# A change to a kernel

A Trainium2 kernel in raw Bass. Each change is traced through the code before it is run; then its result is given, and at the end why.

## The inputs

From the reference program:

~~~python
kernel_name = 'mk_dlrm_tower_d1_rec_r8_f91a1b'
~~~

The reference program's inputs, by name, type and shape:

~~~text
dense_ctx: float32 [2048, 16]
ids: int32 [2048, 39]
tbl_0: float32 [1000, 16]
tbl_1: float32 [1000, 16]
tbl_2: float32 [125000, 16]
tbl_3: float32 [12500, 16]
tbl_4: float32 [12500, 16]
tbl_5: float32 [1000, 16]
tbl_6: float32 [125000, 16]
tbl_7: float32 [12500, 16]
tbl_8: float32 [125000, 16]
tbl_9: float32 [12500, 16]
tbl_10: float32 [1000, 16]
tbl_11: float32 [1250, 16]
tbl_12: float32 [125000, 16]
tbl_13: float32 [125000, 16]
tbl_14: float32 [1000, 16]
tbl_15: float32 [12500, 16]
tbl_16: float32 [125000, 16]
tbl_17: float32 [1000, 16]
tbl_18: float32 [1250, 16]
tbl_19: float32 [1250, 16]
tbl_20: float32 [125000, 16]
tbl_21: float32 [125000, 16]
tbl_22: float32 [12500, 16]
tbl_23: float32 [12500, 16]
tbl_24: float32 [1000, 16]
tbl_25: float32 [1000, 16]
tbl_26: float32 [125000, 16]
tbl_27: float32 [1250, 16]
tbl_28: float32 [125000, 16]
tbl_29: float32 [125000, 16]
tbl_30: float32 [12500, 16]
tbl_31: float32 [12500, 16]
tbl_32: float32 [1000, 16]
tbl_33: float32 [125000, 16]
tbl_34: float32 [1000, 16]
tbl_35: float32 [125000, 16]
tbl_36: float32 [12500, 16]
tbl_37: float32 [1000, 16]
tbl_38: float32 [12500, 16]
W_top1: float32 [272, 512]
b_top1: float32 [512]
W_top2: float32 [512, 256]
b_top2: float32 [256]
W_top3: float32 [256, 1]
L0_rec_W0: float32 [128, 1521]
L0_rec_W1: float32 [128, 4992]
~~~

## The kernel

This version passes the check below.

~~~python
import numpy as np
import concourse.bass as bass
from concourse import mybir
from contextlib import ExitStack
F = 39
D = 16
B = 2048
H = 128
SHIFTS = (F + 1) // 2
PER_TILE = 3
KT = -(-SHIFTS // PER_TILE)
ROWS = PER_TILE * F
TB = 128
TILES = B // TB
CB = 32
COLS = CB * D
CPT = TB // CB
TPI = 2
CPI = CPT * TPI
NB = TB * TPI
ITERS = B // NB
Q = COLS // 128
QB = CB // Q
FO = F + 1
ET = 4
DPB = D // ET
H1, H2 = 512, 256
M1, M2 = H1 // 128, H2 // 128
ET_STEPS = ((2, 4), (2, 5), (2, 6), (3, 0))
MLP1_STEPS = ((6, 0), (6, 1), (6, 2), (6, 4), (6, 5), (6, 6))
MLP2_STEPS = ((7, 1), (7, 2), (7, 3), (7, 4))
MLP3_STEP = (7, 6)
LO_RING = 2
RING = 4
REPS = KT + 1
REP_BANKS = 3
LAYER1 = ((0, 2, 1, 1, 1, 1, 1),) + 3 * ((2, 1, 1, 1, 1, 1, 1),) + ((2, 2, 1, 1, 1, 1, 0),)
def after(engine, semaphore, value):
    if isinstance(value, int) and value <= 0:
        return
    engine.wait_ge(semaphore, value)
def rows_of(k):
    return min(PER_TILE, SHIFTS - k * PER_TILE) * F
def fields_at(c, k):
    if not 1 <= c <= len(LAYER1):
        return range(0)
    first = sum(map(sum, LAYER1[:c - 1])) + sum(LAYER1[c - 1][:k])
    return range(first, first + LAYER1[c - 1][k])
def rep_bank(c, item):
    n = c * REPS + item
    return n % REP_BANKS if n + 1 < CPI * REPS else (n - 2) % REP_BANKS
def rep_before(c, item):
    bank, back = rep_bank(c, item), 0
    while True:
        item -= 1
        if item < 0:
            item, c, back = KT, (c - 1) % CPI, back + 1
        if rep_bank(c, item) == bank:
            return back, item
def chunk_after(it, c):
    return (it, c + 1) if c + 1 < CPI else (it + 1, 0)
def chunk_before(it, c):
    return (it, c - 1) if c else (it - 1, CPI - 1)
def cin_tower(nc, dense_t, ids, tables, w_top1, b_top1, w_top2, b_top2, w_top3, w0, w1,
              select, identity, out):
    f32, f32r, i32 = mybir.dt.float32, mybir.dt.float32r, mybir.dt.int32
    ALU = mybir.AluOpType
    ACT = mybir.ActivationFunctionType
    ctx = ExitStack()
    with ctx:
        def sb(name, shape, dt=f32):
            return ctx.enter_context(nc.sbuf_tensor(name, shape, dt))
        def ps(name, shape, dt=f32):
            return ctx.enter_context(nc.psum_tensor(name, shape, dt))
        def sem(name):
            return ctx.enter_context(nc.semaphore(name))
        SELECTED = ROWS + SHIFTS * F + 2 * FO
        select_r = sb("select_r", [2 * F, SELECTED], f32r)
        ident = sb("ident", [128, 128])
        w0_hi = sb("w0_hi", [ROWS, KT, H], f32r)
        w0_lo = sb("w0_lo", [ROWS, KT, H], f32r)
        w1T = sb("w1T", [H, F, H])
        wt1_cin = sb("wt1_cin", [128, 2, H1])
        wt1_dense = sb("wt1_dense", [D, H1])
        wt2 = sb("wt2", [128, M1, H2])
        wt3 = sb("wt3", [128, M2])
        bias1 = sb("bias1", [128, M1])
        bias2 = sb("bias2", [128, M2])
        ids_sb = [sb(f"ids_sb{n}", [128, F], i32) for n in range(2)]
        e_rows = [sb(f"e_rows{n}", [128, F * D]) for n in range(2)]
        e_parts = sb("e_parts", [128, D, 2, F])
        eT = [sb(f"eT{n}", [2 * F, TB, D], f32r) for n in range(2)]
        e3 = [sb(f"e3_{n}", [ROWS, COLS]) for n in range(2)]
        products = sb("products", [ROWS, RING, COLS])
        product_hi = sb("product_hi", [ROWS, RING, COLS], f32r)
        product_lo = sb("product_lo", [ROWS, LO_RING, COLS], f32r)
        x1 = sb("x1", [H, COLS])
        x1T_hi = sb("x1T_hi", [128, Q, H], f32r)
        x1T_lo = sb("x1T_lo", [128, Q, H], f32r)
        e_cols = sb("e_cols", [128, Q, 2, FO], f32r)
        e_diag = [sb(f"e_diag{n}", [128, QB, Q, 2, FO], f32r) for n in range(2)]
        G = sb("G", [H, FO, 2 * NB])
        staging = G[:, :, :].rearrange("p f b -> p (f b)")
        w0_both = staging[0:ROWS, 0:2 * KT * H].rearrange("p (a k h) -> p a k h", a=2, k=KT)
        w0_sum = w0_both[:, 0, :, :]
        select_f = staging[0:2 * F, 2 * KT * H:2 * KT * H + SELECTED]
        z2 = sb("z2", [H, NB])
        dense_now = sb("dense_now", [D, NB])
        h1 = sb("h1", [128, M1, NB])
        h2 = sb("h2", [128, M2, NB])
        y = sb("y", [1, NB])
        rep_ps = [ps(f"rep_ps{n}", [128, COLS]) for n in range(REP_BANKS)]
        x1_ps = ps("x1_ps", [H, COLS])
        aux_ps = ps("aux_ps", [128, 512])
        g_ps = [ps(f"g_ps{n}", [128, QB * FO]) for n in range(2)]
        mlp_ps = ps("mlp_ps", [128, 2, NB])
        consts_loaded = sem("consts_loaded")
        w0_loaded = sem("w0_loaded")
        w1_loaded = sem("w1_loaded")
        dense_loaded = sem("dense_loaded")
        mlp_loaded = sem("mlp_loaded")
        select_ready = sem("select_ready")
        w0_step = sem("w0_step")
        w0_split = sem("w0_split")
        ids_loaded = [sem(f"ids_loaded{n}") for n in range(2)]
        gathered = [sem(f"gathered{n}") for n in range(2)]
        tiles_begun = sem("tiles_begun")
        e_hi_ready = sem("e_hi_ready")
        split_done = sem("split_done")
        eT_in_ps = sem("eT_in_ps")
        eT_ready = sem("eT_ready")
        e3_in_ps = sem("e3_in_ps")
        e3_ready = sem("e3_ready")
        rep_in_ps = sem("rep_in_ps")
        product_ready = sem("product_ready")
        hi_ready = sem("hi_ready")
        lo_ready = sem("lo_ready")
        contracted = sem("contracted")
        x1_ready = sem("x1_ready")
        e_in_ps = sem("e_in_ps")
        e_cols_ready = sem("e_cols_ready")
        e_diag_ready = sem("e_diag_ready")
        x1T_in_ps = sem("x1T_in_ps")
        x1T_hi_ready = sem("x1T_hi_ready")
        x1T_lo_ready = sem("x1T_lo_ready")
        g_in_ps = sem("g_in_ps")
        e_diag_free = sem("e_diag_free")
        g_ready = sem("g_ready")
        z2_in_ps = sem("z2_in_ps")
        z2_ready = sem("z2_ready")
        h1_in_ps = sem("h1_in_ps")
        h1_ready = sem("h1_ready")
        h2_in_ps = sem("h2_in_ps")
        h2_ready = sem("h2_ready")
        y_in_ps = sem("y_in_ps")
        y_ready = sem("y_ready")
        y_stored = sem("y_stored")
        block = ctx.enter_context(nc.Block())
        @block.sync
        def _(sp):
            for slot in range(TPI):
                sp.dma_start(ids_sb[slot][:, :], ids[slot * TB:(slot + 1) * TB, :]).then_inc(ids_loaded[slot], 16)
            sp.dma_start(ident[:, :], identity).then_inc(consts_loaded, 16)
            sp.dma_start(select_f, select).then_inc(consts_loaded, 16)
            sp.dma_start(w0_both, w0).then_inc(w0_loaded, 16)
            sp.dma_start(w1T[:, :, :], w1).then_inc(w1_loaded, 16)
            sp.dma_start(wt1_cin[:, :, :], w_top1[0:2 * H, :].rearrange("(k p) n -> p k n", p=128)).then_inc(mlp_loaded, 16)
            sp.dma_start(wt1_dense[:, :], w_top1[2 * H:2 * H + D, :]).then_inc(mlp_loaded, 16)
            sp.dma_start(wt2[:, :, :], w_top2.rearrange("(k p) n -> p k n", p=128)).then_inc(mlp_loaded, 16)
            sp.dma_start(wt3[:, :], w_top3).then_inc(mlp_loaded, 16)
            sp.dma_start(bias1[:, :], b_top1).then_inc(mlp_loaded, 16)
            sp.dma_start(bias2[:, :], b_top2).then_inc(mlp_loaded, 16)
            def spread(it, c):
                g = it * CPI + c
                sp.wait_ge(e_cols_ready, g + 1)
                sp.wait_ge(e_diag_free, g + 1)
                for b in range(QB):
                    sp.dma_start(e_diag[c % 2][b * D:(b + 1) * D, b, :, :, :].rearrange("p q a f -> p (q a f)").bitcast(f32),
                                 e_cols[b * D:(b + 1) * D, :, :, :].rearrange("p q a f -> p (q a f)").bitcast(f32)).then_inc(e_diag_ready, 16)
            def load_dense(it):
                after(sp, h1_in_ps, 2 * it)
                sp.dma_start(dense_now[:, :], dense_t[:, bass.ds(it * NB, NB)]).then_inc(dense_loaded, 16)
            def store_y(it):
                sp.wait_ge(y_ready, it + 1)
                sp.dma_start(out.rearrange("b o -> o b")[:, bass.ds(it * NB, NB)], y[:, :]).then_inc(y_stored, 16)
            def body(it, first=False, final=False):
                for c in range(CPI):
                    spread(it, c)
                    if c == 2 and not first:
                        load_dense(it - 1)
                    if c % CPT == 0 and not final:
                        slot = c // CPT
                        sp.wait_ge(gathered[slot], (it + 1) * (16 * F))
                        sp.dma_start(ids_sb[slot][:, :], ids[bass.ds((it + 1) * NB + slot * TB, TB), :]).then_inc(ids_loaded[slot], 16)
                if not first:
                    store_y(it - 1)
            body(0, first=True)
            with sp.Fori(1, ITERS - 1) as it:
                body(it)
            body(ITERS - 1, final=True)
            load_dense(ITERS - 1)
            store_y(ITERS - 1)
            sp.wait_ge(y_stored, 16 * ITERS)
        @block.gpsimd
        def _(pool):
            def body(it):
                for slot in range(TPI):
                    pool.wait_ge(ids_loaded[slot], it * 16 + 16)
                    after(pool, split_done, (it - 1) * TPI + slot + 1)
                    pool.sem_inc(tiles_begun, 1)
                    for f in range(F):
                        nc.gpsimd.indirect_dma_start(
                            out=e_rows[slot][:, f * D:(f + 1) * D], out_offset=None, in_=tables[f],
                            in_offset=bass.IndirectOffsetOnAxis(ap=ids_sb[slot][:, f:f + 1], axis=0),
                        ).then_inc(gathered[slot], 16)
            body(0)
            with pool.Fori(1, ITERS) as it:
                body(it)
        @block.tensor
        def _(pe):
            def columns(c):
                return eT[c // CPT][:, :, :].rearrange("r b d -> r (b d)")[:, c % CPT * COLS:(c % CPT + 1) * COLS]
            def transpose_e(t, n):
                pe.wait_ge(split_done, t + 1)
                after(pe, eT_ready, t * ET + n)
                for m in range(DPB):
                    last = nc.tensor.transpose(aux_ps[0:2 * F, m * TB:(m + 1) * TB],
                                               e_parts[:, n * DPB + m, :, :].rearrange("b q f -> b (q f)"), ident[:, :])
                last.then_inc(eT_in_ps, 1)
            def replicate(it, c, item):
                g = it * CPI + c
                if item == 0 and c % CPT == 0:
                    pe.wait_ge(eT_ready, (it * TPI + c // CPT + 1) * ET)
                back, before = rep_before(c, item)
                if before == 0:
                    after(pe, e3_ready, g - back + 1)
                else:
                    after(pe, product_ready, (g - back) * KT + before)
                bank = rep_ps[rep_bank(c, item)]
                if item == 0:
                    nc.tensor.matmul(bank[0:ROWS, :], select_r[:, 0:ROWS], columns(c), start=True, stop=True).then_inc(e3_in_ps, 1)
                else:
                    rows, at = rows_of(item - 1), item * ROWS
                    nc.tensor.matmul(bank[0:rows, :], select_r[:, at:at + rows], columns(c), start=True, stop=True).then_inc(rep_in_ps, 1)
            def contract(it, c, k):
                g = it * CPI + c
                if k == 0:
                    after(pe, x1_ready, g)
                pe.wait_ge(hi_ready, g * KT + k + 1)
                rows, slot = rows_of(k), (c * KT + k) % RING
                nc.tensor.matmul(x1_ps[:, :], w0_hi[0:rows, k, :], product_hi[0:rows, slot, :], start=(k == 0), stop=False)
                nc.tensor.matmul(x1_ps[:, :], w0_lo[0:rows, k, :], product_hi[0:rows, slot, :], start=False, stop=False)
                pe.wait_ge(lo_ready, g * KT + k + 1)
                last = nc.tensor.matmul(x1_ps[:, :], w0_hi[0:rows, k, :], product_lo[0:rows, (c * KT + k) % LO_RING, :],
                                        start=False, stop=(k == KT - 1))
                last.then_inc(contracted, 1)
            def spread_e(it, c):
                after(pe, x1T_lo_ready, it * CPI + c)
                for q in range(Q):
                    last = nc.tensor.matmul(aux_ps[:, q * 2 * FO:(q + 1) * 2 * FO], columns(c)[:, q * 128:(q + 1) * 128],
                                            select_r[:, ROWS + SHIFTS * F:SELECTED], start=True, stop=True)
                last.then_inc(e_in_ps, 1)
            def transpose_x1(it, c, final=False):
                g = it * CPI + c
                pe.wait_ge(x1_ready, g + 1)
                pe.wait_ge(e_cols_ready, g + 1)
                if (c % CPT, 0) == (2, 0) and not final:
                    pe.wait_ge(eT_ready, (it * TPI + c // CPT + 2) * ET)
                for q in range(Q):
                    last = nc.tensor.transpose(aux_ps[:, q * 128:(q + 1) * 128], x1[:, q * 128:(q + 1) * 128], ident[:, :])
                last.then_inc(x1T_in_ps, 1)
            def make_g(it, c, q):
                g = it * CPI + c
                if q == 0:
                    pe.wait_ge(x1T_hi_ready, g + 1)
                    pe.wait_ge(x1T_lo_ready, g + 1)
                    pe.wait_ge(e_diag_ready, (g + 1) * (16 * QB))
                after(pe, g_ready, Q * g + q - 1)
                for n, (x, part) in enumerate(((x1T_hi, 0), (x1T_hi, 1), (x1T_lo, 0))):
                    last = nc.tensor.matmul(g_ps[q % 2][:, :], x[:, q, :], e_diag[c % 2][:, :, q, part, :],
                                            start=(n == 0), stop=(n == 2))
                last.then_inc(e_diag_free if q == Q - 1 else g_in_ps, 1)
            def layer1(it, fields):
                for j in fields:
                    if j == 0:
                        pe.wait_ge(g_ready, Q * CPI * (it + 1))
                        after(pe, y_ready, it)
                    last = nc.tensor.matmul(mlp_ps[:, 0, :], w1T[:, j, :], G[:, j, bass.ds(it % 2 * NB, NB)],
                                            start=(j == 0), stop=(j == F - 1))
                    if j == F - 1:
                        last.then_inc(z2_in_ps, 1)
            def mlp1(it, third):
                if third == 0:
                    pe.wait_ge(z2_ready, it + 1)
                    pe.wait_ge(dense_loaded, 16 * (it + 1))
                if third == 3:
                    pe.wait_ge(h1_ready, it * M1 + 2)
                operands = ((wt1_cin[:, 0, :], G[:, F, bass.ds(it % 2 * NB, NB)]), (wt1_dense[:, :], dense_now[:, :]),
                            (wt1_cin[:, 1, :], z2[:, :]))
                for n in (2 * third, 2 * third + 1):
                    m, part = n // 3, n % 3
                    weights, x = operands[part]
                    last = nc.tensor.matmul(mlp_ps[:, m % 2, :], weights[:, m * 128:(m + 1) * 128], x,
                                            start=(part == 0), stop=(part == 2))
                if third % 3 == 2:
                    last.then_inc(h1_in_ps, 1)
            def mlp2(it, quarter):
                if quarter == 0:
                    pe.wait_ge(h1_ready, (it + 1) * M1)
                for n in (2 * quarter, 2 * quarter + 1):
                    m, k = n // M1, n % M1
                    last = nc.tensor.matmul(mlp_ps[:, m, :], wt2[:, k, m * 128:(m + 1) * 128], h1[:, k, :],
                                            start=(k == 0), stop=(k == M1 - 1))
                if quarter == 3:
                    last.then_inc(h2_in_ps, 1)
            def mlp3(it):
                pe.wait_ge(h2_ready, (it + 1) * M2)
                for k in range(M2):
                    last = nc.tensor.matmul(mlp_ps[0:1, 0, :], wt3[:, k:k + 1], h2[:, k, :], start=(k == 0), stop=(k == M2 - 1))
                last.then_inc(y_in_ps, 1)
            def chunk(it, c, first=False, final=False):
                has_last = not (first and c == 0)
                has_next = not (final and c == CPI - 1)
                next_tile = it * TPI + c // CPT + 1
                makes_eT = not (final and c >= CPT)
                last = chunk_before(it, c)
                for k in range(KT):
                    for item in ((k + 5, k + 6) if k == KT - 1 else (k + 5,)):
                        if item < REPS:
                            replicate(it, c, item)
                        elif has_next:
                            replicate(*chunk_after(it, c), item - REPS)
                    if makes_eT and (c % CPT, k) in ET_STEPS:
                        if (c % CPT, k) == ET_STEPS[0]:
                            pe.wait_ge(e_cols_ready, it * CPI + c + 1)
                        transpose_e(next_tile, ET_STEPS.index((c % CPT, k)))
                    if has_last:
                        if k == 1:
                            transpose_x1(*last, final and c >= CPT)
                        if k >= KT - Q:
                            make_g(*last, k - (KT - Q))
                    if k == 3:
                        spread_e(it, c)
                    if not first:
                        layer1(it - 1, fields_at(c, k))
                        if (c, k) in MLP1_STEPS:
                            mlp1(it - 1, MLP1_STEPS.index((c, k)))
                        if (c, k) in MLP2_STEPS:
                            mlp2(it - 1, MLP2_STEPS.index((c, k)))
                        if (c, k) == MLP3_STEP:
                            mlp3(it - 1)
                    contract(it, c, k)
            pe.wait_ge(consts_loaded, 32)
            for n in range(ET):
                transpose_e(0, n)
            pe.wait_ge(select_ready, 1)
            pe.wait_ge(w0_split, 2)
            for item in range(5):
                replicate(0, 0, item)
            for c in range(CPI):
                chunk(0, c, first=True)
            pe.wait_ge(w1_loaded, 16)
            pe.wait_ge(mlp_loaded, 6 * 16)
            with pe.Fori(1, ITERS - 1) as it:
                for c in range(CPI):
                    chunk(it, c)
            end = ITERS - 1
            for c in range(CPI):
                chunk(end, c, final=True)
            transpose_x1(end, CPI - 1)
            for q in range(Q):
                make_g(end, CPI - 1, q)
            layer1(end, range(F))
            for n in range(len(MLP1_STEPS)):
                mlp1(end, n)
            for n in range(len(MLP2_STEPS)):
                mlp2(end, n)
            mlp3(end)
        @block.scalar
        def _(act):
            def copy_eT(slot, t, n):
                act.wait_ge(eT_in_ps, t * ET + n + 1)
                nc.scalar.copy(eT[slot][:, :, n * DPB:(n + 1) * DPB].rearrange("r b d -> r d b"),
                               aux_ps[0:2 * F, :].rearrange("r (d b) -> r d b", b=TB)).then_inc(eT_ready, 1)
            def copy_e3(it, c):
                act.wait_ge(e3_in_ps, it * CPI + c + 1)
                nc.scalar.copy(e3[c % 2][:, :], rep_ps[rep_bank(c, 0)][0:ROWS, :]).then_inc(e3_ready, 1)
            def round_product(it, c, k):
                g = it * CPI + c
                act.wait_ge(product_ready, g * KT + k + 1)
                after(act, contracted, g * KT + k + 1 - RING)
                n, rows = c * KT + k, rows_of(k)
                nc.scalar.copy(product_hi[0:rows, n % RING, :], products[0:rows, n % RING, :]).then_inc(hi_ready, 1)
            def copy_x1(it, c):
                act.wait_ge(contracted, (it * CPI + c + 1) * KT)
                nc.scalar.copy(x1[:, :], x1_ps[:, :]).then_inc(x1_ready, 1)
            def round_x1T(it, c):
                act.wait_ge(x1T_in_ps, it * CPI + c + 1)
                nc.scalar.copy(x1T_hi[:, :, :].rearrange("p q i -> p (q i)"), aux_ps[:, :]).then_inc(x1T_hi_ready, 1)
            def copy_g(it, c, q):
                if q == Q - 1:
                    act.wait_ge(e_diag_free, it * CPI + c + 3)
                else:
                    act.wait_ge(g_in_ps, (it * CPI + c) * (Q - 1) + q + 1)
                nc.scalar.copy(G[:, :, bass.ds(it % 2 * NB + c * CB + q * QB, QB)].rearrange("i f b -> i b f"),
                               g_ps[q % 2][:, :].rearrange("i (b f) -> i b f", f=FO)).then_inc(g_ready, 1)
            def copy_z2(it):
                act.wait_ge(z2_in_ps, it + 1)
                nc.scalar.copy(z2[:, :], mlp_ps[:, 0, :]).then_inc(z2_ready, 1)
            def relu1(it, pair):
                act.wait_ge(h1_in_ps, it * 2 + pair + 1)
                for m in (2 * pair, 2 * pair + 1):
                    nc.scalar.activation(h1[:, m, :], mlp_ps[:, m % 2, :], ACT.Relu, bias=bias1[:, m:m + 1]).then_inc(h1_ready, 1)
            def relu2(it):
                act.wait_ge(h2_in_ps, it + 1)
                for m in range(M2):
                    nc.scalar.activation(h2[:, m, :], mlp_ps[:, m, :], ACT.Relu, bias=bias2[:, m:m + 1]).then_inc(h2_ready, 1)
            def copy_y(it):
                act.wait_ge(y_in_ps, it + 1)
                after(act, y_stored, 16 * it)
                nc.scalar.copy(y[:, :], mlp_ps[0:1, 0, :]).then_inc(y_ready, 1)
            def chunk(it, c, first=False, final=False):
                has_last = not (first and c == 0)
                has_next = not (final and c == CPI - 1)
                next_tile = it * TPI + c // CPT + 1
                makes_eT = not (final and c >= CPT)
                last = chunk_before(it, c)
                for k in range(KT):
                    if k + 1 < KT:
                        round_product(it, c, k + 1)
                    elif has_next:
                        round_product(*chunk_after(it, c), 0)
                    if k == 0 and has_last:
                        copy_x1(*last)
                    if k == KT - 4 and has_next:
                        copy_e3(*chunk_after(it, c))
                    c1, k1 = (c, k - 1) if k else (c - 1, KT - 1)
                    if makes_eT and (c % CPT, k) in ET_STEPS:
                        copy_eT((c // CPT + 1) % TPI, next_tile, ET_STEPS.index((c % CPT, k)))
                    if k > KT - Q and has_last:
                        copy_g(*last, k1 - (KT - Q))
                    if k == 0 and not (first and c <= 1):
                        copy_g(*chunk_before(*last), Q - 1)
                    if not first and c1 >= 0:
                        if len(fields_at(c1, k1)) and fields_at(c1, k1)[-1] == F - 1:
                            copy_z2(it - 1)
                        if (c1, k1) in MLP1_STEPS[2::3]:
                            relu1(it - 1, MLP1_STEPS[2::3].index((c1, k1)))
                        if (c1, k1) == MLP2_STEPS[-1]:
                            relu2(it - 1)
                    if k == 1 and has_last:
                        round_x1T(*last)
                    if (c, k) == MLP3_STEP and not first:
                        copy_y(it - 1)
            for n in range(ET):
                copy_eT(0, 0, n)
            act.wait_ge(mlp_loaded, 6 * 16)
            copy_e3(0, 0)
            round_product(0, 0, 0)
            for c in range(CPI):
                chunk(0, c, first=True)
            with act.Fori(1, ITERS - 1) as it:
                for c in range(CPI):
                    chunk(it, c)
            end = ITERS - 1
            for c in range(CPI):
                chunk(end, c, final=True)
            copy_x1(end, CPI - 1)
            copy_g(end, CPI - 2, Q - 1)
            round_x1T(end, CPI - 1)
            for q in range(Q):
                copy_g(end, CPI - 1, q)
            copy_z2(end)
            for pair in range(M1 // 2):
                relu1(end, pair)
            relu2(end)
            copy_y(end)
        @block.vector
        def _(dve):
            dve.wait_ge(consts_loaded, 32)
            nc.vector.tensor_copy(select_r[:, :], select_f).then_inc(select_ready, 1)
            for n in range(2):
                nc.vector.memset(e_diag[n][:, :, :, :, :].bitcast(f32), 0.0).then_inc(e_diag_free, 1)
            nc.vector.memset(e_cols[:, :, 0, F].bitcast(f32), 1.0)
            nc.vector.memset(e_cols[:, :, 1, F].bitcast(f32), 0.0)
            dve.wait_ge(w0_loaded, 16)
            nc.vector.memset(w0_both[0:F, 1, 0, :], 0.0).then_inc(w0_step, 1)
            dve.wait_ge(w0_step, 1)
            nc.vector.tensor_tensor(w0_sum, w0_sum, w0_both[:, 1, :, :], ALU.add).then_inc(w0_step, 1)
            dve.wait_ge(w0_step, 2)
            nc.vector.tensor_copy(w0_hi[:, :, :], w0_sum).then_inc(w0_split, 1)
            dve.wait_ge(w0_split, 1)
            nc.vector.tensor_tensor(w0_lo[:, :, :], w0_sum, w0_hi[:, :, :].bitcast(f32), ALU.subtract).then_inc(w0_split, 1)
            def split_hi(t, it, slot):
                dve.wait_ge(gathered[slot], (it + 1) * (16 * F))
                after(dve, eT_in_ps, ET * t)
                nc.vector.tensor_copy(e_parts[:, :, 0, :].bitcast(f32r),
                                      e_rows[slot][:, :].rearrange("b (f d) -> b d f", d=D)).then_inc(e_hi_ready, 1)
            def split_lo(t, slot):
                dve.wait_ge(e_hi_ready, t + 1)
                nc.vector.tensor_tensor(e_parts[:, :, 1, :], e_rows[slot][:, :].rearrange("b (f d) -> b d f", d=D),
                                        e_parts[:, :, 0, :], ALU.subtract).then_inc(split_done, 1)
            def multiply(it, c, k):
                g = it * CPI + c
                n, rows = c * KT + k, rows_of(k)
                if k == 0:
                    dve.wait_ge(e3_ready, g + 1)
                dve.wait_ge(rep_in_ps, g * KT + k + 1)
                nc.vector.tensor_tensor(products[0:rows, n % RING, :], rep_ps[rep_bank(c, k + 1)][0:rows, :],
                                        e3[c % 2][0:rows, :], ALU.mult).then_inc(product_ready, 1)
            def lower_part(it, c, k):
                g = it * CPI + c
                n, rows = c * KT + k, rows_of(k)
                dve.wait_ge(hi_ready, g * KT + k + 1)
                after(dve, contracted, g * KT + k + 1 - LO_RING)
                nc.vector.tensor_tensor(product_lo[0:rows, n % LO_RING, :], products[0:rows, n % RING, :],
                                        product_hi[0:rows, n % RING, :].bitcast(f32), ALU.subtract).then_inc(lo_ready, 1)
            def copy_e(it, c):
                g = it * CPI + c
                dve.wait_ge(e_in_ps, g + 1)
                after(dve, e_diag_ready, g * (16 * QB))
                nc.vector.tensor_copy(e_cols[:, :, :, 0:F], aux_ps[:, 0:Q * 2 * FO].rearrange("p (q a f) -> p q a f", a=2, f=FO)[:, :, :, 0:F]).then_inc(e_cols_ready, 1)
            def lower_x1T(it, c):
                dve.wait_ge(x1T_hi_ready, it * CPI + c + 1)
                nc.vector.tensor_tensor(x1T_lo[:, :, :].rearrange("p q i -> p (q i)"), aux_ps[:, :],
                                        x1T_hi[:, :, :].rearrange("p q i -> p (q i)").bitcast(f32),
                                        ALU.subtract).then_inc(x1T_lo_ready, 1)
            def chunk(it, c, first=False, final=False):
                has_last = not (first and c == 0)
                has_next = not (final and c == CPI - 1)
                last = chunk_before(it, c)
                for k in range(KT):
                    if k + 1 < KT:
                        multiply(it, c, k + 1)
                    elif has_next:
                        multiply(*chunk_after(it, c), 0)
                    lower_part(it, c, k)
                    if k == 4:
                        copy_e(it, c)
                    if k == 2 and has_last:
                        lower_x1T(*last)
                    if c == 1 and k == 4:
                        split_hi(it * TPI + 1, it, 1)
                    if c == 1 and k == 6:
                        split_lo(it * TPI + 1, 1)
                    if c == CPT + 1 and k == 4 and not final:
                        split_hi(it * TPI + 2, it + 1, 0)
                    if c == CPT + 1 and k == 6 and not final:
                        split_lo(it * TPI + 2, 0)
            split_hi(0, 0, 0)
            split_lo(0, 0)
            multiply(0, 0, 0)
            for c in range(CPI):
                chunk(0, c, first=True)
            with dve.Fori(1, ITERS - 1) as it:
                for c in range(CPI):
                    chunk(it, c)
            end = ITERS - 1
            for c in range(CPI):
                chunk(end, c, final=True)
            lower_x1T(end, CPI - 1)
_INS = ["dense_ctx", "ids"] + [f"tbl_{f}" for f in range(F)] + [
    "W_top1", "b_top1", "W_top2", "b_top2", "W_top3", "L0_rec_W0", "L0_rec_W1"]
def _constants():
    copies = np.zeros((2, F, ROWS + SHIFTS * F), np.float32)
    for j in range(F):
        for s in range(PER_TILE):
            copies[:, j, s * F + j] = 1.0
        for s in range(SHIFTS):
            copies[:, (j + s) % F, ROWS + s * F + j] = 1.0
    parts = np.zeros((2, F, 2, FO), np.float32)
    for part in range(2):
        parts[part, np.arange(F), part, np.arange(F)] = 1.0
    select = np.concatenate([copies.reshape(2 * F, -1), parts.reshape(2 * F, -1)], axis=1)
    return {"select": select, "identity": np.eye(128, dtype=np.float32)}
def kernel(**inputs):
    import concourse.bacc as _bacc
    from concourse.bass_utils import run_bass_kernel_spmd as _run
    nc = _bacc.Bacc("TRN2", target_bir_lowering=False, num_devices=1)
    arrays, aps = {}, {}
    given = {name: np.ascontiguousarray(inputs[name]) for name in _INS}
    given.update(_constants())
    w0 = given["L0_rec_W0"].reshape(H, F, F)
    j = np.tile(np.arange(F), KT * PER_TILE)
    k = (j + np.repeat(np.arange(KT * PER_TILE), F)) % F
    both = np.stack([w0[:, j, k], w0[:, k, j]])
    given["L0_rec_W0"] = np.ascontiguousarray(both.reshape(2, H, KT, ROWS).transpose(3, 0, 2, 1))
    given["L0_rec_W1"] = np.ascontiguousarray(given["L0_rec_W1"].reshape(H, H, F).transpose(1, 2, 0))
    given["dense_ctx"] = np.ascontiguousarray(given["dense_ctx"].T)
    for name in ("b_top1", "b_top2", "W_top3"):
        given[name] = np.ascontiguousarray(given[name].reshape(-1, 128).T)
    for name, a in given.items():
        arrays[f"in_{name}_dram"] = a
        aps[name] = nc.dram_tensor(f"in_{name}_dram", a.shape, mybir.dt.from_np(a.dtype), kind="ExternalInput").ap()
    out = nc.dram_tensor("out_0_dram", (B, 1), mybir.dt.float32, kind="ExternalOutput").ap()
    cin_tower(nc, aps["dense_ctx"], aps["ids"], [aps[f"tbl_{f}"] for f in range(F)], aps["W_top1"], aps["b_top1"],
              aps["W_top2"], aps["b_top2"], aps["W_top3"], aps["L0_rec_W0"], aps["L0_rec_W1"],
              aps["select"], aps["identity"], out)
    r = _run(nc, [arrays], core_ids=[0])
    return r.results[0]["out_0_dram"]
~~~

## The check

Each version is built for the chip and then run in the instruction-level simulator with its race detector on. The run must end, and the outputs must be finite and agree with the reference within bounds. A version can fail by a data race, a semaphore race, a deadlock, NaN or inf, wrong values, a read of memory that it has not written, or a refusal by the build. The simulator fills memory that was never written with NaN and refuses most reads of bytes that still belong to an earlier tile.

## Change 1, to the kernel above

~~~diff
--- before.py
+++ after.py
@@ -26,7 +26,7 @@
 DPB = D // ET
 H1, H2 = 512, 256
 M1, M2 = H1 // 128, H2 // 128
-ET_STEPS = ((2, 4), (2, 5), (2, 6), (3, 0))
+ET_STEPS = ((2, 3), (2, 4), (2, 5), (2, 6))
 MLP1_STEPS = ((6, 0), (6, 1), (6, 2), (6, 4), (6, 5), (6, 6))
 MLP2_STEPS = ((7, 1), (7, 2), (7, 3), (7, 4))
 MLP3_STEP = (7, 6)
@@ -62,7 +62,7 @@
 def chunk_before(it, c):
     return (it, c - 1) if c else (it - 1, CPI - 1)
 def cin_tower(nc, dense_t, ids, tables, w_top1, b_top1, w_top2, b_top2, w_top3, w0, w1,
-              select, identity, out):
+              select, identity, e_scratch, out):
     f32, f32r, i32 = mybir.dt.float32, mybir.dt.float32r, mybir.dt.int32
     ALU = mybir.AluOpType
     ACT = mybir.ActivationFunctionType
@@ -74,8 +74,8 @@
             return ctx.enter_context(nc.psum_tensor(name, shape, dt))
         def sem(name):
             return ctx.enter_context(nc.semaphore(name))
-        SELECTED = ROWS + SHIFTS * F + 2 * FO
-        select_r = sb("select_r", [2 * F, SELECTED], f32r)
+        SELECTED = ROWS + SHIFTS * F
+        select_r = sb("select_r", [2 * FO, SELECTED], f32r)
         ident = sb("ident", [128, 128])
         w0_hi = sb("w0_hi", [ROWS, KT, H], f32r)
         w0_lo = sb("w0_lo", [ROWS, KT, H], f32r)
@@ -88,8 +88,8 @@
         bias2 = sb("bias2", [128, M2])
         ids_sb = [sb(f"ids_sb{n}", [128, F], i32) for n in range(2)]
         e_rows = [sb(f"e_rows{n}", [128, F * D]) for n in range(2)]
-        e_parts = sb("e_parts", [128, D, 2, F])
-        eT = [sb(f"eT{n}", [2 * F, TB, D], f32r) for n in range(2)]
+        e_parts = sb("e_parts", [128, D, 2, FO])
+        eT = [sb(f"eT{n}", [2 * FO, TB, D], f32r) for n in range(2)]
         e3 = [sb(f"e3_{n}", [ROWS, COLS]) for n in range(2)]
         products = sb("products", [ROWS, RING, COLS])
         product_hi = sb("product_hi", [ROWS, RING, COLS], f32r)
@@ -97,13 +97,12 @@
         x1 = sb("x1", [H, COLS])
         x1T_hi = sb("x1T_hi", [128, Q, H], f32r)
         x1T_lo = sb("x1T_lo", [128, Q, H], f32r)
-        e_cols = sb("e_cols", [128, Q, 2, FO], f32r)
         e_diag = [sb(f"e_diag{n}", [128, QB, Q, 2, FO], f32r) for n in range(2)]
         G = sb("G", [H, FO, 2 * NB])
         staging = G[:, :, :].rearrange("p f b -> p (f b)")
         w0_both = staging[0:ROWS, 0:2 * KT * H].rearrange("p (a k h) -> p a k h", a=2, k=KT)
         w0_sum = w0_both[:, 0, :, :]
-        select_f = staging[0:2 * F, 2 * KT * H:2 * KT * H + SELECTED]
+        select_f = staging[0:2 * FO, 2 * KT * H:2 * KT * H + SELECTED]
         z2 = sb("z2", [H, NB])
         dense_now = sb("dense_now", [D, NB])
         h1 = sb("h1", [128, M1, NB])
@@ -137,9 +136,8 @@
         lo_ready = sem("lo_ready")
         contracted = sem("contracted")
         x1_ready = sem("x1_ready")
-        e_in_ps = sem("e_in_ps")
-        e_cols_ready = sem("e_cols_ready")
-        e_diag_ready = sem("e_diag_ready")
+        e_stored = sem("e_stored")
+        e_diag_ready = [sem(f"e_diag_ready{n}") for n in range(2)]
         x1T_in_ps = sem("x1T_in_ps")
         x1T_hi_ready = sem("x1T_hi_ready")
         x1T_lo_ready = sem("x1T_lo_ready")
@@ -170,13 +168,18 @@
             sp.dma_start(wt3[:, :], w_top3).then_inc(mlp_loaded, 16)
             sp.dma_start(bias1[:, :], b_top1).then_inc(mlp_loaded, 16)
             sp.dma_start(bias2[:, :], b_top2).then_inc(mlp_loaded, 16)
+            def store_parts(t, first_row):
+                sp.wait_ge(split_done, t + 1)
+                sp.dma_start(e_scratch[bass.ds(first_row, TB), :, :], e_parts[:, :, :, :].rearrange("b d q f -> b d (q f)")).then_inc(e_stored, 16)
             def spread(it, c):
                 g = it * CPI + c
-                sp.wait_ge(e_cols_ready, g + 1)
+                if isinstance(it, int) and g == 0:
+                    sp.wait_ge(e_stored, 16)
                 sp.wait_ge(e_diag_free, g + 1)
+                rows = e_scratch[bass.ds(it * NB + c * CB, CB), :, :].rearrange("(q b) d x -> b d q x", b=QB)
                 for b in range(QB):
-                    sp.dma_start(e_diag[c % 2][b * D:(b + 1) * D, b, :, :, :].rearrange("p q a f -> p (q a f)").bitcast(f32),
-                                 e_cols[b * D:(b + 1) * D, :, :, :].rearrange("p q a f -> p (q a f)").bitcast(f32)).then_inc(e_diag_ready, 16)
+                    sp.dma_start(e_diag[c % 2][b * D:(b + 1) * D, b, :, :, :].rearrange("p q a f -> p q (a f)").bitcast(f32),
+                                 rows[b]).then_inc(e_diag_ready[c % 2], 16)
             def load_dense(it):
                 after(sp, h1_in_ps, 2 * it)
                 sp.dma_start(dense_now[:, :], dense_t[:, bass.ds(it * NB, NB)]).then_inc(dense_loaded, 16)
@@ -186,6 +189,8 @@
             def body(it, first=False, final=False):
                 for c in range(CPI):
                     spread(it, c)
+                    if c % CPT == 1 and not (final and c >= CPT):
+                        store_parts(it * TPI + c // CPT + 1, it * NB + (c // CPT + 1) * TB)
                     if c == 2 and not first:
                         load_dense(it - 1)
                     if c % CPT == 0 and not final:
@@ -194,6 +199,7 @@
                         sp.dma_start(ids_sb[slot][:, :], ids[bass.ds((it + 1) * NB + slot * TB, TB), :]).then_inc(ids_loaded[slot], 16)
                 if not first:
                     store_y(it - 1)
+            store_parts(0, 0)
             body(0, first=True)
             with sp.Fori(1, ITERS - 1) as it:
                 body(it)
@@ -224,7 +230,7 @@
                 pe.wait_ge(split_done, t + 1)
                 after(pe, eT_ready, t * ET + n)
                 for m in range(DPB):
-                    last = nc.tensor.transpose(aux_ps[0:2 * F, m * TB:(m + 1) * TB],
+                    last = nc.tensor.transpose(aux_ps[0:2 * FO, m * TB:(m + 1) * TB],
                                                e_parts[:, n * DPB + m, :, :].rearrange("b q f -> b (q f)"), ident[:, :])
                 last.then_inc(eT_in_ps, 1)
             def replicate(it, c, item):
@@ -254,28 +260,24 @@
                 last = nc.tensor.matmul(x1_ps[:, :], w0_hi[0:rows, k, :], product_lo[0:rows, (c * KT + k) % LO_RING, :],
                                         start=False, stop=(k == KT - 1))
                 last.then_inc(contracted, 1)
-            def spread_e(it, c):
-                after(pe, x1T_lo_ready, it * CPI + c)
-                for q in range(Q):
-                    last = nc.tensor.matmul(aux_ps[:, q * 2 * FO:(q + 1) * 2 * FO], columns(c)[:, q * 128:(q + 1) * 128],
-                                            select_r[:, ROWS + SHIFTS * F:SELECTED], start=True, stop=True)
-                last.then_inc(e_in_ps, 1)
             def transpose_x1(it, c, final=False):
                 g = it * CPI + c
                 pe.wait_ge(x1_ready, g + 1)
-                pe.wait_ge(e_cols_ready, g + 1)
+                after(pe, x1T_lo_ready, g)
                 if (c % CPT, 0) == (2, 0) and not final:
                     pe.wait_ge(eT_ready, (it * TPI + c // CPT + 2) * ET)
                 for q in range(Q):
                     last = nc.tensor.transpose(aux_ps[:, q * 128:(q + 1) * 128], x1[:, q * 128:(q + 1) * 128], ident[:, :])
                 last.then_inc(x1T_in_ps, 1)
-            def make_g(it, c, q):
+            def make_g(it, c, q, final=False):
                 g = it * CPI + c
                 if q == 0:
                     pe.wait_ge(x1T_hi_ready, g + 1)
                     pe.wait_ge(x1T_lo_ready, g + 1)
-                    pe.wait_ge(e_diag_ready, (g + 1) * (16 * QB))
+                    pe.wait_ge(e_diag_ready[c % 2], (it * (CPI // 2) + c // 2 + 1) * (16 * QB))
                 after(pe, g_ready, Q * g + q - 1)
+                if q == Q - 1 and c % CPT == 2 and not final:
+                    pe.wait_ge(e_stored, (it * TPI + c // CPT + 2) * 16)
                 for n, (x, part) in enumerate(((x1T_hi, 0), (x1T_hi, 1), (x1T_lo, 0))):
                     last = nc.tensor.matmul(g_ps[q % 2][:, :], x[:, q, :], e_diag[c % 2][:, :, q, part, :],
                                             start=(n == 0), stop=(n == 2))
@@ -332,15 +334,13 @@
                             replicate(*chunk_after(it, c), item - REPS)
                     if makes_eT and (c % CPT, k) in ET_STEPS:
                         if (c % CPT, k) == ET_STEPS[0]:
-                            pe.wait_ge(e_cols_ready, it * CPI + c + 1)
+                            after(pe, x1T_lo_ready, it * CPI + c)
                         transpose_e(next_tile, ET_STEPS.index((c % CPT, k)))
                     if has_last:
                         if k == 1:
                             transpose_x1(*last, final and c >= CPT)
                         if k >= KT - Q:
-                            make_g(*last, k - (KT - Q))
-                    if k == 3:
-                        spread_e(it, c)
+                            make_g(*last, k - (KT - Q), final and c >= CPT)
                     if not first:
                         layer1(it - 1, fields_at(c, k))
                         if (c, k) in MLP1_STEPS:
@@ -381,7 +381,7 @@
             def copy_eT(slot, t, n):
                 act.wait_ge(eT_in_ps, t * ET + n + 1)
                 nc.scalar.copy(eT[slot][:, :, n * DPB:(n + 1) * DPB].rearrange("r b d -> r d b"),
-                               aux_ps[0:2 * F, :].rearrange("r (d b) -> r d b", b=TB)).then_inc(eT_ready, 1)
+                               aux_ps[0:2 * FO, :].rearrange("r (d b) -> r d b", b=TB)).then_inc(eT_ready, 1)
             def copy_e3(it, c):
                 act.wait_ge(e3_in_ps, it * CPI + c + 1)
                 nc.scalar.copy(e3[c % 2][:, :], rep_ps[rep_bank(c, 0)][0:ROWS, :]).then_inc(e3_ready, 1)
@@ -481,8 +481,8 @@
             nc.vector.tensor_copy(select_r[:, :], select_f).then_inc(select_ready, 1)
             for n in range(2):
                 nc.vector.memset(e_diag[n][:, :, :, :, :].bitcast(f32), 0.0).then_inc(e_diag_free, 1)
-            nc.vector.memset(e_cols[:, :, 0, F].bitcast(f32), 1.0)
-            nc.vector.memset(e_cols[:, :, 1, F].bitcast(f32), 0.0)
+            nc.vector.memset(e_parts[:, :, 0, F], 1.0)
+            nc.vector.memset(e_parts[:, :, 1, F], 0.0)
             dve.wait_ge(w0_loaded, 16)
             nc.vector.memset(w0_both[0:F, 1, 0, :], 0.0).then_inc(w0_step, 1)
             dve.wait_ge(w0_step, 1)
@@ -494,12 +494,13 @@
             def split_hi(t, it, slot):
                 dve.wait_ge(gathered[slot], (it + 1) * (16 * F))
                 after(dve, eT_in_ps, ET * t)
-                nc.vector.tensor_copy(e_parts[:, :, 0, :].bitcast(f32r),
+                after(dve, e_stored, 16 * t)
+                nc.vector.tensor_copy(e_parts[:, :, 0, 0:F].bitcast(f32r),
                                       e_rows[slot][:, :].rearrange("b (f d) -> b d f", d=D)).then_inc(e_hi_ready, 1)
             def split_lo(t, slot):
                 dve.wait_ge(e_hi_ready, t + 1)
-                nc.vector.tensor_tensor(e_parts[:, :, 1, :], e_rows[slot][:, :].rearrange("b (f d) -> b d f", d=D),
-                                        e_parts[:, :, 0, :], ALU.subtract).then_inc(split_done, 1)
+                nc.vector.tensor_tensor(e_parts[:, :, 1, 0:F], e_rows[slot][:, :].rearrange("b (f d) -> b d f", d=D),
+                                        e_parts[:, :, 0, 0:F], ALU.subtract).then_inc(split_done, 1)
             def multiply(it, c, k):
                 g = it * CPI + c
                 n, rows = c * KT + k, rows_of(k)
@@ -515,11 +516,6 @@
                 after(dve, contracted, g * KT + k + 1 - LO_RING)
                 nc.vector.tensor_tensor(product_lo[0:rows, n % LO_RING, :], products[0:rows, n % RING, :],
                                         product_hi[0:rows, n % RING, :].bitcast(f32), ALU.subtract).then_inc(lo_ready, 1)
-            def copy_e(it, c):
-                g = it * CPI + c
-                dve.wait_ge(e_in_ps, g + 1)
-                after(dve, e_diag_ready, g * (16 * QB))
-                nc.vector.tensor_copy(e_cols[:, :, :, 0:F], aux_ps[:, 0:Q * 2 * FO].rearrange("p (q a f) -> p q a f", a=2, f=FO)[:, :, :, 0:F]).then_inc(e_cols_ready, 1)
             def lower_x1T(it, c):
                 dve.wait_ge(x1T_hi_ready, it * CPI + c + 1)
                 nc.vector.tensor_tensor(x1T_lo[:, :, :].rearrange("p q i -> p (q i)"), aux_ps[:, :],
@@ -535,8 +531,6 @@
                     elif has_next:
                         multiply(*chunk_after(it, c), 0)
                     lower_part(it, c, k)
-                    if k == 4:
-                        copy_e(it, c)
                     if k == 2 and has_last:
                         lower_x1T(*last)
                     if c == 1 and k == 4:
@@ -562,17 +556,13 @@
 _INS = ["dense_ctx", "ids"] + [f"tbl_{f}" for f in range(F)] + [
     "W_top1", "b_top1", "W_top2", "b_top2", "W_top3", "L0_rec_W0", "L0_rec_W1"]
 def _constants():
-    copies = np.zeros((2, F, ROWS + SHIFTS * F), np.float32)
+    copies = np.zeros((2, FO, ROWS + SHIFTS * F), np.float32)
     for j in range(F):
         for s in range(PER_TILE):
             copies[:, j, s * F + j] = 1.0
         for s in range(SHIFTS):
             copies[:, (j + s) % F, ROWS + s * F + j] = 1.0
-    parts = np.zeros((2, F, 2, FO), np.float32)
-    for part in range(2):
-        parts[part, np.arange(F), part, np.arange(F)] = 1.0
-    select = np.concatenate([copies.reshape(2 * F, -1), parts.reshape(2 * F, -1)], axis=1)
-    return {"select": select, "identity": np.eye(128, dtype=np.float32)}
+    return {"select": copies.reshape(2 * FO, -1), "identity": np.eye(128, dtype=np.float32)}
 def kernel(**inputs):
     import concourse.bacc as _bacc
     from concourse.bass_utils import run_bass_kernel_spmd as _run
@@ -593,8 +583,9 @@
         arrays[f"in_{name}_dram"] = a
         aps[name] = nc.dram_tensor(f"in_{name}_dram", a.shape, mybir.dt.from_np(a.dtype), kind="ExternalInput").ap()
     out = nc.dram_tensor("out_0_dram", (B, 1), mybir.dt.float32, kind="ExternalOutput").ap()
+    e_scratch = nc.dram_tensor("e_scratch", (B, D, 2 * FO), mybir.dt.float32, kind="Internal").ap()
     cin_tower(nc, aps["dense_ctx"], aps["ids"], [aps[f"tbl_{f}"] for f in range(F)], aps["W_top1"], aps["b_top1"],
               aps["W_top2"], aps["b_top2"], aps["W_top3"], aps["L0_rec_W0"], aps["L0_rec_W1"],
-              aps["select"], aps["identity"], out)
+              aps["select"], aps["identity"], e_scratch, out)
     r = _run(nc, [arrays], core_ids=[0])
     return r.results[0]["out_0_dram"]
~~~

### Trace

1. Hunks in order.
- `ET_STEPS` moves from (2,4)..(3,0) to (2,3)..(2,6). It governs `aux_ps`, `eT_in_ps` and `eT_ready`.
- `SELECTED` loses the 2*FO columns. `select_r`, `select_f` and `eT` grow from 78 to 80 rows. `e_parts` becomes [128,16,2,40].
- `e_cols`, `spread_e`, `copy_e`, `e_in_ps` and `e_cols_ready` go. `e_scratch` in DRAM and `e_stored` arrive, and `e_diag_ready` becomes two semaphores.
- SP gains `store_parts`; `spread` reads `e_scratch`.
- PE: `transpose_x1` and the first ET step wait on `x1T_lo_ready`; `make_g` has a new `e_diag_ready` count and an `e_stored` wait at c % 4 == 2.
- DVE memsets column 39 of `e_parts`; `split_hi` also waits on `e_stored`. The host constants change to match.

2. Shapes. KT = 7, Q = 4, QB = 8, REPS = 8, CPI = 8, ITERS = 8. SELECTED = 117 + 780 = 897, and `copies.reshape(80, -1)` is [80,897], equal to `select_f`. Staging ends at 1792 + 897 = 2689 of 20480 columns. `e_parts` grows by 128 bytes per partition, while `e_cols` frees 1280. The transpose takes [128,80] to `aux_ps[0:80, 128 columns]`, and `copy_eT` reads the same 80 rows. K = 80 for both `select_r` and `columns(c)`.

3. Could the constant 1.0 in field 39 leak into the replicated fields? `copies` sets only rows j and (j + s) % F, never row 39, so those products are 1·0. No leak.

4. Layout of `e_diag`. `rows` is 32 batch rows split "(q b)" with b = 8, so `rows[b]` is [16 d, 4 q, 80]. The destination is [16, 4, 80] at partitions b*16 to b*16+15. In `x1T`, partition p of block q is column q*128 + b*16 + d, that is batch q*8 + b. The two agree. The last 80 words are (part, field), as in `e_scratch`'s "(q f)", with column 39 equal to 1 in part 0 and 0 in part 1, the values `e_cols` had.

5. Rounding. The hi part is written through `bitcast(f32r)`. The lo part in `e_parts` is plain f32, formerly passed through `select_r` and rounded. It is a residual of the hi rounding, so any rounding of it at the matmul is far below its own size. Both DMA sides are f32 thanks to `.bitcast(f32)`, so no cast is asked of the HWDGE queue. The destination form is that of the old spread.

6. Is every byte of `e_parts` written before the first store and transpose? Fields 0..38 come from `split_hi` and `split_lo`. Field 39 comes from the two memsets, which precede `split_lo(0, 0)` on DVE, with three later waits on DVE's own `w0_step` and `w0_split`. The Trainium skill has VectorE as a strict FIFO, and readers wait on `split_done` 1. All 80 columns are present.

7. `e_parts` reuse. `split_hi` for tile t waits `after(dve, eT_in_ps, ET * t)` and `after(dve, e_stored, 16 * t)`: for t = 1, four transposes and one store; for t = 15, 60 and 240. Both readers of tile t−1 are finished. Only one store is ever in flight, because store t waits `split_done` t+1, which follows that wait. No ambiguity on `e_stored`.

8. DRAM read after write: `spread` waits on `e_stored` only when g == 0. What covers tile 1? Spread at g = 4 waits `e_diag_free >= 5`: two memsets plus `make_g` of chunks 0, 1 and 2. Chunk 2's last `make_g` waits `e_stored` (0 + 0 + 2)*16 = 32, which is tiles 0 and 1. At g = 8 the count 9 needs chunk 6, which waited (0 + 1 + 2)*16 = 48, tile 2. In the last iteration chunk 2 of it = 7 waits 16*16 = 256, tile 15; chunk 6 skips by `final`. The skill makes a dependent DMA safe by the issuer's wait on full completion, here carried through PE's in-order matmul increment. Covered.

9. `e_diag_ready`. Each chunk adds 8*16 = 128 on its parity. Chunk 0 waits 128, chunk 2 waits 256, chunk 7 of it = 7 waits (28 + 3 + 1)*128 = 4096. The next chunk of that parity issues only after `e_diag_free` shows the previous one consumed, so the counts do not mix.

10. `aux_ps`, with the `e_cols_ready` waits gone. `transpose_x1` for g waits `after(pe, x1T_lo_ready, g)`: DVE's last read of chunk g−1, itself after ACT's read through `x1T_hi_ready`. At (2,3) PE waits `x1T_lo_ready` = g, so chunk 1's transposes have been read. Each later ET step waits `eT_ready` of the step before. In chunk 3, `transpose_x1` of chunk 2 waits `eT_ready` (t+2)*4. For the first `transpose_x1`, g = 0, the initial eT reads were awaited by `replicate(0, 0, 0)` through `eT_ready` 4. Bank users are serialised.

11. Would the earlier ET step deadlock? At (2,3) PE issues `replicate` item 0 of the next chunk, then the transposes. ACT at (2,3) does `round_product(2,4)`, `copy_e3`, then `copy_eT`, the same order. PE's x1T wait needs ACT at k = 1 and DVE at k = 2, both earlier. `split_done` for the next tile comes from DVE at (1,6). At (2,4) PE's wait on `eT_ready` is met by ACT's (2,3) copy. No circle.

12. SP order. After `spread(it,1)`, `store_parts` waits DVE (1,6). PE reaches chunk 2 needing only e_diag of chunks 0 and 1, already issued. The store precedes PE's `e_stored` wait, which sits in chunk 3 at k = 6. At c = 5 the store waits DVE (5,6), whose gather used ids loaded at c = 0. `store_y` after c = 7 waits on ACT (7,6), while spread of the next chunk 0 is wanted only in PE chunk 1 at k = 3. The queue advances.

13. Other removed waits. `columns(c)` loses its reader `spread_e`; the rewrite of `eT[slot]` follows PE transposes issued after the last `replicate` read. `x1T_hi` rewriting follows `x1T_in_ps`, issued after the earlier `make_g` on PE. Nothing else rested on `copy_e`.

14. Weighing. The riskiest new access is `spread` reading `e_scratch` with no direct wait for tiles past 0; `pe.wait_ge(e_stored, (it * TPI + c // CPT + 2) * 16)` with `e_diag_free` closes it. Remaining doubt is the builder's acceptance of the Internal tensor and the split slice. The expectation is a pass.

Verdict before the run: it passes the check (chance of passing: 85 in 100).

### Result

The version passed the check.

## Why change 1 passed

A near version failed with a semaphore race:

~~~text
SemaphoreRace: PE (I-1276) waits for semaphore $126 e_diag_ready >= 128, which can be met by SP (I-68) (incremented it to 16), SP (I-69) (incremented it to 32), SP (I-70) (incremented it to 48), SP (I-71) (incremented it to 64), SP (I-72) (incremented it to 80), SP (I-73) (incremented it to 96), SP (I-74) (incremented it to 112), SP (I-75) (incremented it to 128) and also by SP (I-79) (incremented it to 144), SP (I-80) (incremented it to 160), SP (I-81) (incremented it to 176), SP (I-82) (incremented it to 192), SP (I-83) (incremented it to 208), SP (I-84) (incremented it to 224), SP (I-85) (incremented it to 240), SP (I-86) (incremented it to 256): on hardware the wait may pass after either [cut]
~~~

From that version to this one (the hunks that bear on the fault; 4 others are left out):

~~~diff
--- before.py
+++ after.py
@@ -140,5 +138,5 @@
         x1_ready = sem("x1_ready")
         e_stored = sem("e_stored")
-        e_diag_ready = sem("e_diag_ready")
+        e_diag_ready = [sem(f"e_diag_ready{n}") for n in range(2)]
         x1T_in_ps = sem("x1T_in_ps")
         x1T_hi_ready = sem("x1T_hi_ready")
@@ -173,15 +171,14 @@
             def store_parts(t, first_row):
                 sp.wait_ge(split_done, t + 1)
-                sp.dma_start(e_scratch[first_row, :, :], e_parts[:, :, :, :].rearrange("b d q f -> b d (q f)")).then_inc(e_stored, 16)
+                sp.dma_start(e_scratch[bass.ds(first_row, TB), :, :], e_parts[:, :, :, :].rearrange("b d q f -> b d (q f)")).then_inc(e_stored, 16)
             def spread(it, c):
                 g = it * CPI + c
-                free_now, first_row = snapped(sp, g + 1), snapped(sp, it * NB + c * CB)
-                if c % CPT == 0:
-                    sp.wait_ge(e_stored, (it * TPI + c // CPT + 1) * 16)
-                sp.wait_ge(e_diag_free, free_now)
-                rows = e_scratch[bass.ds(first_row, CB), :, :].rearrange("(q b) d x -> b d q x", b=QB)
+                if isinstance(it, int) and g == 0:
+                    sp.wait_ge(e_stored, 16)
+                sp.wait_ge(e_diag_free, g + 1)
+                rows = e_scratch[bass.ds(it * NB + c * CB, CB), :, :].rearrange("(q b) d x -> b d q x", b=QB)
                 for b in range(QB):
                     sp.dma_start(e_diag[c % 2][b * D:(b + 1) * D, b, :, :, :].rearrange("p q a f -> p q (a f)").bitcast(f32),
-                                 rows[b]).then_inc(e_diag_ready, 16)
+                                 rows[b]).then_inc(e_diag_ready[c % 2], 16)
             def load_dense(it):
                 after(sp, h1_in_ps, 2 * it)
@@ -273,11 +270,13 @@
                     last = nc.tensor.transpose(aux_ps[:, q * 128:(q + 1) * 128], x1[:, q * 128:(q + 1) * 128], ident[:, :])
                 last.then_inc(x1T_in_ps, 1)
-            def make_g(it, c, q):
+            def make_g(it, c, q, final=False):
                 g = it * CPI + c
                 if q == 0:
                     pe.wait_ge(x1T_hi_ready, g + 1)
                     pe.wait_ge(x1T_lo_ready, g + 1)
-                    pe.wait_ge(e_diag_ready, (g + 1) * (16 * QB))
+                    pe.wait_ge(e_diag_ready[c % 2], (it * (CPI // 2) + c // 2 + 1) * (16 * QB))
                 after(pe, g_ready, Q * g + q - 1)
+                if q == Q - 1 and c % CPT == 2 and not final:
+                    pe.wait_ge(e_stored, (it * TPI + c // CPT + 2) * 16)
                 for n, (x, part) in enumerate(((x1T_hi, 0), (x1T_hi, 1), (x1T_lo, 0))):
                     last = nc.tensor.matmul(g_ps[q % 2][:, :], x[:, q, :], e_diag[c % 2][:, :, q, part, :],
~~~

The easiest break is PE's wait for the diagonal blocks. `spread(it, c)` waits for `e_diag_free` to reach g + 1, and for chunk 1 it has no other wait of its own in either version. The two memsets already give 2, so SP may issue chunk 0's and chunk 1's eight DMAs with nothing consumed.

In the near version both chunks raise one `e_diag_ready`. The message shows this: PE's wait for 128 can be met by I-68 to I-75 (16 to 128) and also by I-79 to I-86 (144 to 256). The original kernel used one semaphore safely because `copy_e` waited `after(dve, e_diag_ready, g * (16 * QB))` before raising `e_cols_ready`, on which the next spread waited. Removing `e_cols` removed that chain.

Here `e_diag_ready[c % 2]` separates the two chunks. Within one parity, spread g needs g+1 on `e_diag_free`: two memsets plus the last `make_g` of chunks 0 to g−2. PE issues that `make_g` after its wait for chunk g−2, so no later same-parity increment can precede it.

The rule is in the message, and the Trainium skill's DMA page agrees: completions of a later DMA can fill an earlier DMA's count, so while both are in flight on one semaphore a wait for the earlier one's count alone can be met by either; the page's advice is one semaphore per in-flight slot. The chip effect for the near version is not run.

The trace in hindsight. The forecast was right. Step 9 decided it: 8 × 16 = 128 per chunk and parity, 256 for chunk 2, (28 + 3 + 1) × 128 = 4096 for the last, with `e_diag_free` separating equal parities. The near version's message confirms that this was the place to check.

Recounted: three sentences are inexact. Step 5 says the destination form is that of the old spread; the old one was [16, 320] and the new one is [16, 4, 80], over the same bytes. Step 7's "four transposes" are four counts of `eT_in_ps`, each raised after four transposes. Step 13's "Nothing else rested on `copy_e`" is too wide: the order that made one `e_diag_ready` safe rested on its wait, a loss that the split in step 9 makes harmless. Step 8's values 5, 9, 32, 48 and 256 hold, as do 2689 and 20480 in step 2.

Step 14 ranked `e_scratch` as riskiest, while the near run failed at `e_diag_ready`, already closed in step 9. Its open doubt about the Internal tensor and the split slice rested on unseen builder behaviour; the pass settles it for the build and simulator, not for a chip.

To carry over. When a change removes a staging buffer between DMA batches, check which of its waits kept two batches from being in flight on one completion semaphore. If they can now overlap, check for one semaphore per slot, with reuse of a slot gated by a consumer that waited for it.
